# A change to a kernel

A Trainium2 kernel in raw Bass. Each change is traced through the code before it is run; then its result is given, and at the end why.

## The inputs

The reference program's inputs, by name, type and shape:

~~~text
x: float32 [32, 32, 512]
ctx_1024: float32 [32, 257, 512]
mask_Bx1xS2_if1: int32 [32, 1, 257]
L0_xattn_Wq: float32 [512, 512]
L0_xattn_bq: float32 [512]
L0_xattn_Wk: float32 [512, 512]
L0_xattn_bk: float32 [512]
L0_xattn_Wv: float32 [512, 512]
L0_xattn_bv: float32 [512]
L0_xattn_Wo: float32 [512, 512]
L0_xattn_bo: float32 [512]
L0_attn_qkv_weights: float32 [512, 1536]
L0_ffn_q_w: float32 [512, 512]
L0_ffn_q_b: float32 [512]
L0_ffn_k_w: float32 [512, 256]
L0_ffn_k_b: float32 [256]
L0_ffn_v_w: float32 [512, 256]
L0_ffn_v_b: float32 [256]
L0_ffn_o_w: float32 [512, 512]
L0_ffn_o_b: float32 [512]
L0_ffn_router_w: float32 [512, 8]
L0_ffn_router_b: float32 [8]
L0_ffn_w1: float32 [8, 512, 1024]
L0_ffn_b1: float32 [8, 1024]
L0_ffn_w2: float32 [8, 1024, 512]
L0_ffn_b2: float32 [8, 512]
L1_attn_Wq: float32 [2, 128, 512]
L1_attn_Wk: float32 [128, 512]
L1_attn_Wv: float32 [128, 512]
L1_attn_Wo: float32 [512, 256]
L1_ffn_router_w: float32 [8, 512]
L1_ffn_w1: float32 [8, 512, 2048]
L1_ffn_w2: float32 [8, 2048, 512]
~~~

## The kernel

This version passes the check below. Parts that the changes do not touch are left out, as marked.

~~~python
from contextlib import ExitStack
import numpy as np
import concourse.bass as bass
from concourse import mybir
F32 = mybir.dt.float32
F32R = mybir.dt.float32r
I32 = mybir.dt.int32
U32 = mybir.dt.uint32
ALU = mybir.AluOpType
ACT = mybir.ActivationFunctionType
X = mybir.AxisListType.X
ds = bass.ds
P = 128
B, S, D = 32, 32, 512
# ... lines 15 to 18 left out
NB = P // S
SL = 4
H, DH = 16, 32
G = 4
LAT, KPH = 256, 16
E = 8
ST = 2 * B * S // P + E - 1
F0, F1 = 1024, 2048
HS = 128
# ... lines 28 to 39 left out
def tables():
# ... lines 41 to 47 left out
    theta = np.float32(10000.0) ** (np.float32(-2.0) * np.arange(0, HS, 2, dtype=np.float32) / np.float32(HS))
# ... lines 49 to 75 left out
class Core:
    def __init__(self, nc, ctx, A):
        self.nc, self.A = nc, A
        self.sb = lambda name, shape, dt=F32: ctx.enter_context(nc.sbuf_tensor(name, shape, dt))
        self.x = self.sb("x", [P, T, D])
        self.rows = self.sb("rows", [P, T, D])
# ... lines 82 to 88 left out
        dram = lambda name, rows: nc.dram_tensor(name, [rows, D], F32, kind="Internal").ap()
        self.rows_out = dram("rows_out", (T + 1) * P)
        self.sums = [dram(f"sums{n}", (T + 1) * P) for n in range(2)]
        self.v_last = nc.dram_tensor("v_last", [B, D], F32, kind="Internal").ap()
# ... lines 93 to 95 left out
def phase_cross0(nc, core):
# ... lines 97 to 100 left out
    with ExitStack() as ctx:
        sb = lambda name, shape, dt=F32: ctx.enter_context(nc.sbuf_tensor("c0_" + name, shape, dt))
        sem = semaphores(nc, ctx, "c0_")
        pb = lambda name, banks: ctx.enter_context(nc.psum_tensor("c0_" + name, [P, banks, 512], F32))
        wq, wo = sb("wq", [P, K, D]), sb("wo", [P, K, D])
        wk, wv = core.rows[:, 0:K, :], core.rows[:, K:2 * K, :]
        wkh, wkl, wvh, wvl = (sb(n, [P, K, D], F32R) for n in ("wkh", "wkl", "wvh", "wvl"))
        zero = sb("zero", [P, D])
        bq, bk = sb("bq", [P, G]), sb("bk", [P, G])
        bv, bo = sb("bv", [P, D]), sb("bo", [P, D])
# ... lines 111 to 118 left out
        xn = sb("xn", [P, D])
# ... lines 120 to 122 left out
        v = sb("v", [P, 2, 2, D])
        vlast = sb("vlast", [B, D])
# ... lines 125 to 129 left out
        o = sb("o", [P, D])
        oT = sb("oT", [P, K, P])
        KV = pb("KV", 3)
        SC = pb("SC", 2)
# ... lines 134 to 170 left out
        def _(sp):
# ... lines 172 to 204 left out
            for spare in (core.rows_out, *core.sums):
# ... lines 206 to 256 left out
        def _(dve):
# ... lines 258 to 296 left out
            dve.tensor_tensor(klast[:].rearrange("p b g -> p g b"), SC[:, 0, 0:G * B].rearrange("p (g b) -> p g b", g=G),
# ... lines 298 to 307 left out
            def tile(j, first=False, last=False):
# ... lines 309 to 313 left out
                for b in range(NB):
                    i, s = NB * j + b, b % 2
                    more = not (last and b == NB - 1)
                    for hf in range(2):
                        heads = slice(2 * hf, 2 * hf + 2)
                        dve.drain()
                        dve.wait_ge(scores_ready, 2 * i + hf + 1)
                        dve.scalar_tensor_tensor(sm[:, s, heads, :], SC[:, :, 0:SK], float(DH) ** -0.5,
# ... lines 322 to 324 left out
                        dve.tensor_reduce(nmax[:, s, heads], sm[:, s, heads, :], X, ALU.max, negate=True)\
# ... lines 326 to 360 left out
        def _(act):
# ... lines 362 to 365 left out
            def copy_t(out, u, bank):
                act.wait_ge(t_ready, u)
                act.activation(out, TB[:, bank, 0:out.free_size()], ACT.Copy).then_inc(t_free[bank], 1)
            def high_ctx(r, loads, slot, e):
                act.wait_ge(ctx_in[r], 16 * loads)
                act.activation(ctxh[:, slot, :, e, :], raw[:, r], ACT.Copy).then_inc(ctx_high, 1)
            act.wait_ge(wk_in, 16)
            act.activation(wkh[:], wk, ACT.Copy).then_inc(w_high, 1)
# ... lines 374 to 376 left out
            act.activation(wvh[:], wv, ACT.Copy).then_inc(w_high, 1)
# ... lines 378 to 410 left out
        def _(pe):
            def free(bank, v):
# ... lines 413 to 418 left out
            def make_q(v):
                free(0, v)
# ... lines 421 to 435 left out
            def scores(i, b, hf):
                pe.wait_ge(masked, 2 * i + hf + 1)
                pe.sem_inc(scores_begun, 1)
                for g in range(G):
                    for r in range(2 * hf, 2 * hf + 2):
                        rows = slice(S * r, S * r + S)
                        op = pe.matmul(SC[S * g:S * g + S, r % 2, 0:SK], qT[rows, g, b, :], kT[rows, b // 2, b % 2, g, :],
# ... lines 443 to 458 left out
            for g in range(G):
                for k in range(K):
                    op = pe.matmul(SC[:, 0, B * g:B * g + B], wk[:, k, P * g:P * g + P], lastT[:, k, :],
# ... lines 462 to 467 left out
            def turn(j, n):
                free(n % 2, USES // 2 * j + n // 2)
# ... lines 470 to 475 left out
            def output(j, n):
                turn(j, n)
                free(0, USES // 2 * j + (n - 1) // 2 + 1)
# ... lines 479 to 486 left out
            def tile(j, first=False, last=False):
                for b in range(NB):
                    i, s = NB * j + b, b % 2
                    slot = (b // 2 + 1) % 2
                    keys, values = not (last and b >= 2), not (last and b == NB - 1)
# ... lines 492 to 516 left out
                    if values:
# ... lines 518 to 526 left out
                    if values:
# ... lines 528 to 547 left out
def phase_self0(nc, core):
    A, x, tab = core.A, core.x, core.tab
    with ExitStack() as ctx:
# ... lines 551 to 554 left out
        CHUNKS = ("Q", "K", "V", "LQK", "LV", "OUT")
        DEEP = {c: K for c in CHUNKS} | {"OUT": 2}
        WIDE = {c: D for c in CHUNKS} | {"LV": LAT}
        raw = {c: sb("raw" + c, [P, DEEP[c], WIDE[c]]) for c in CHUNKS}
        high = {c: sb("high" + c, [P, DEEP[c], WIDE[c]], F32R) for c in CHUNKS}
        low = {c: sb("low" + c, [P, DEEP[c], WIDE[c]], F32R) for c in CHUNKS}
        latb, latob = sb("latb", [P, LC]), sb("latob", [P, D])
# ... lines 562 to 564 left out
        xn = [sb(f"xn{n}", [P, D]) for n in range(2)]
        xh, xl = ([sb(f"{a}{n}", [P, K, P], F32R) for n in range(2)] for a in ("xh", "xl"))
        qT, kn, vn = sb("qT", [P, H, 32]), sb("kn", [P, D]), sb("vn", [P, D])
# ... lines 568 to 575 left out
        SC = [ctx.enter_context(nc.psum_tensor(f"s0_SC{n}", [P, 512], F32)) for n in range(2)]
        PV = ctx.enter_context(nc.psum_tensor("s0_PV", [P, 512], F32))
        PIECES = {c: K if c in "QKV" else 1 for c in CHUNKS}
        chunk_in = {c: [sem(f"in{c}{i}") for i in range(PIECES[c])] for c in CHUNKS}
        chunk_high, chunk_low = {c: sem("high" + c) for c in CHUNKS}, {c: sem("low" + c) for c in CHUNKS}
        biases_in, mhalf_set, rows_stored = sem("biases_in"), sem("mhalf_set"), sem("rows_stored")
        var_ready, rstd_ready, xn_ready, xh_ready = ([sem(f"{a}{n}") for n in range(2)] for a in ("var_ready", "rstd_ready", "xn_ready", "xh_ready"))
        made, free = ([sem(f"{a}{n}") for n in range(5)] for a in ("made", "free"))
# ... lines 584 to 590 left out
        BANK = {"Q": 0, "K": 1, "V": 2, "XT1": 3, "LQK": 4, "LV": 0, "AOT": 1, "XT0": 2, "OUT": 3, "LG": 1, "ROWST": 4}
        ORDER = (("Q", 0), ("K", 0), ("V", 0), ("XT1", 1), ("LQK", 1), ("AOT", 2), ("XT0", -1), ("LV", 1), ("OUT", 2), ("LG", 4), ("ROWST", 3))
        LAST_ORDERS = {T + 1: (("LG", 4), ("ROWST", 3), ("AOT", 2), ("LG", 3), ("OUT", 2)), T + 2: (("ROWST", 3), ("LG", 3))}
        PERIODS = range(-1, T + 1)
        place, counts = {}, [0] * 5
        for j in range(-1, T + 3):
            for name, lag in LAST_ORDERS.get(j, ORDER):
                if 0 <= j - lag < T:
                    counts[BANK[name]] += 1
                    place[name, j - lag] = (BANK[name], counts[BANK[name]])
        def bank(name, t):
            return R[:, place[name, t][0], :]
        def wait_made(eng, name, t):
            eng.wait_ge(made[place[name, t][0]], place[name, t][1])
        def wait_read(eng, name, t):
            eng.wait_ge(free[place[name, t][0]], place[name, t][1])
        def piece(a, c, i):
            return a[c][:, i:i + 1, :] if PIECES[c] > 1 else a[c][:]
        def is_tile(t):
            return 0 <= t < T
        block = ctx.enter_context(nc.Block())
        @block.sync
        def _(sp):
            for c in ("Q", "K", "V"):
                n = "QKV".index(c)
                for k in range(K):
                    sp.dma_start(raw[c][:, k, :], A["wqkv"][P * k:P * k + P, D * n:D * n + D]).then_inc(chunk_in[c][k], 16)
# ... lines 618 to 629 left out
        def _(pool):
# ... lines 631 to 636 left out
            def low_chunk(c):
                pool.wait_ge(chunk_high[c], 1)
                pool.tensor_tensor(piece(low, c, 0), piece(raw, c, 0), piece(high, c, 0).bitcast(F32), ALU.subtract).then_inc(chunk_low[c], 1)
# ... lines 640 to 650 left out
        def _(dve):
            by_head = lambda a: a.rearrange("p (h k) -> p h k", h=H)
            flat = lambda a: a.rearrange("p h k -> p (h k)")
# ... lines 654 to 667 left out
            def low_x(n, t):
                dve.wait_ge(xh_ready[n], t + 1)
                dve.tensor_tensor(xl[n][:].rearrange("p k n -> p (k n)"), bank(f"XT{n}", t),
                                  xh[n][:].rearrange("p k n -> p (k n)").bitcast(F32), ALU.subtract)\
                   .then_inc(free[place[f"XT{n}", t][0]], 1)
            def low_chunk(c, first=0, last=K):
                for i in range(first, last):
                    dve.wait_ge(chunk_high[c], i + 1)
                    dve.tensor_tensor(piece(low, c, i), piece(raw, c, i), piece(high, c, i).bitcast(F32), ALU.subtract)\
                       .then_inc(chunk_low[c], 1)
            def add_heads(t):
                dve.wait_ge(pv_made[0], t + 1)
                dve.drain()
                dve.tensor_tensor(hm[:], by_head(PV[:]), ri[0][:].unsqueeze(2).to_broadcast([P, H, DH]), ALU.mult).then_inc(heads_read, 1)
                dve.drain()
                dve.tensor_tensor(x[:, t, :], x[:, t, :], flat(hm[:]), ALU.add)
                variance(1, t)
            def query_T(t):
                wait_made(dve, "Q", t)
                dve.transpose(flat(qT[:]), bank("Q", t)).then_inc(free[place["Q", t][0]], 1)
            def latent_heads(t):
                dve.wait_ge(pv_made[1], t + 1)
                dve.drain()
                dve.tensor_tensor(ao[:].rearrange("p (h k) -> p h k", h=H), PV[:, 0:LAT].rearrange("p (h k) -> p h k", h=H),
                                  ri[1][:].unsqueeze(2).to_broadcast([P, H, KPH]), ALU.mult).then_inc(ao_ready, 1)
            def latent_query_key(t):
# ... lines 694 to 699 left out
                dve.tensor_tensor(lkn[:], bank("LQK", t)[:, LAT:2 * LAT], latb[:, LAT:2 * LAT], ALU.add)\
                   .then_inc(free[place["LQK", t][0]], 1)
                dve.drain()
                dve.transpose(flat(lqT[:]), flat(qpad[:]))
                dve.transpose(lkT[:], lkn[:]).then_inc(lqT_ready, 1)
            def latent_value(t):
                wait_made(dve, "LV", t)
                dve.tensor_tensor(lvn[:], bank("LV", t)[:, 0:LAT], latb[:, 2 * LAT:LC], ALU.add).then_inc(free[place["LV", t][0]], 1)
            def shift0(t):
                dve.wait_ge(sc_made[0], t + 1)
                dve.scalar_tensor_tensor(sm[0][:], by_head(SC[0][:]), float(DH) ** -0.5,
# ... lines 711 to 715 left out
            def shift1(t):
                dve.wait_ge(sc_made[1], t + 1)
                dve.tensor_reduce(nm[1][:], by_head(SC[1][:]), X, ALU.max, negate=True)
                dve.drain()
                dve.tensor_tensor(sm[1][:], by_head(SC[1][:]), nm[1][:].unsqueeze(2).to_broadcast([P, H, S]), ALU.add)\
                   .then_inc(shifted[1], 1)
            def exps(n, t):
                dve.wait_ge(exp_done[n], t + 1)
                dve.transpose(flat(pT[n][:]), flat(sm[n][:])).then_inc(pT_ready[n], 1)
# ... lines 725 to 727 left out
            def low_ao(t):
                dve.wait_ge(aoh_ready, t + 1)
                dve.tensor_tensor(aol[:].rearrange("p k n -> p (k n)"), bank("AOT", t)[:, 0:LAT],
                                  aoh[:].rearrange("p k n -> p (k n)").bitcast(F32), ALU.subtract).then_inc(free[place["AOT", t][0]], 1)
            def output(t):
                wait_made(dve, "OUT", t)
                dve.tensor_tensor(core.rows[:, t, :], bank("OUT", t), latob[:], ALU.add).then_inc(free[place["OUT", t][0]], 1)
            def logits(t):
                wait_made(dve, "LG", t)
                dve.tensor_tensor(lg[:, t, :], bank("LG", t)[:, 0:E], rb[:], ALU.add).then_inc(free[place["LG", t][0]], 1)
            for j in PERIODS:
# ... lines 739 to 777 left out
                if is_tile(j - 4):
                    logits(j - 4)
                if is_tile(j - 1):
                    exps(1, j - 1)
            logits(T - 3)
            latent_heads(T - 1)
            low_ao(T - 1)
            logits(T - 2)
            output(T - 1)
            logits(T - 1)
# ... lines 788 to 799 left out
        def _(act):
            def high_chunk(c, first=0, last=None):
                for i in range(first, last or PIECES[c]):
                    act.wait_ge(chunk_in[c][i], 16)
                    act.activation(piece(high, c, i), piece(raw, c, i), ACT.Copy).then_inc(chunk_high[c], 1)
            def copy(name, t, out):
                wait_made(act, name, t)
                act.activation(out, bank(name, t), ACT.Copy).then_inc(free[place[name, t][0]], 1)
            def high_x(n, t):
                wait_made(act, f"XT{n}", t)
                act.activation(xh[n][:].rearrange("p k n -> p (k n)"), bank(f"XT{n}", t), ACT.Copy).then_inc(xh_ready[n], 1)
            def high_ao(t):
                wait_made(act, "AOT", t)
                act.activation(aoh[:].rearrange("p k n -> p (k n)"), bank("AOT", t)[:, 0:LAT], ACT.Copy).then_inc(aoh_ready, 1)
# ... lines 814 to 816 left out
            def rows_T(t):
                wait_made(act, "ROWST", t)
                act.activation(rowsT[:].rearrange("p k n -> p (k n)"), bank("ROWST", t), ACT.Copy).then_inc(free[place["ROWST", t][0]], 1)
            for j in PERIODS:
                if is_tile(j):
                    if j == 0:
                        high_chunk("V")
                    copy("K", j, kn[:])
                    copy("V", j, vn[:])
# ... lines 826 to 843 left out
                if is_tile(j - 3):
                    rows_T(j - 3)
            rows_T(T - 2)
            high_ao(T - 1)
            rows_T(T - 1)
# ... lines 849 to 851 left out
        def _(pe):
            def open_bank(name, t):
                b, n = place[name, t]
                if n > 1:
                    pe.wait_ge(free[b], n - 1)
            def transposes(name, t, src, count):
# ... lines 858 to 860 left out
                op.then_inc(made[place[name, t][0]], 1)
            def project(name, t, i, x_high, x_low, low_ready):
# ... lines 863 to 869 left out
                if i < 2 * deep:
                    op = pe.matmul(out, x_high[:, i // 2, :], (low, high)[i % 2][name][:, i // 2, :], start=(i == 0), stop=False)
                else:
                    op = pe.matmul(out, x_low[:, i - 2 * deep, :], high[name][:, i - 2 * deep, :], start=False, stop=(i == 3 * deep - 1))
                if i == 3 * deep - 1:
                    op.then_inc(made[place[name, t][0]], 1)
            def self_project(name, t, i):
                if name == "Q" and i == 0:
                    pe.wait_ge(xh_ready[0], t + 1)
                project(name, t, i, xh[0], xl[0], lambda: wait_read(pe, "XT0", t))
            def latent_project(name, t, i):
                if name == "LQK" and i == 0:
                    pe.wait_ge(xh_ready[1], t + 1)
                project(name, t, i, xh[1], xl[1], lambda: wait_read(pe, "XT1", t))
# ... lines 884 to 887 left out
            def heads(out, w, h, lhs, rhs, done):
                for b in range(NB):
                    rows = slice(S * b, S * b + S)
                    op = pe.matmul(out[rows, w * h:w * h + w], lhs[rows, h, :], rhs(rows), start=(h == 0), stop=(h == H - 1),
                                   skip_group_check=True)
                if h == H - 1:
                    op.then_inc(done, 1)
            def scores(t, h):
# ... lines 896 to 900 left out
                heads(SC[0], 32, h, qT, lambda rows: kn[rows, 32 * h:32 * h + 32], sc_made[0])
            def sums(t, h):
                if h == 0:
                    wait_read(pe, "V", t)
                    pe.wait_ge(pT_ready[0], t + 1)
                    if t > 1:
                        pe.wait_ge(ao_ready, t - 1)
                heads(PV, 32, h, pT[0], lambda rows: vn[rows, 32 * h:32 * h + 32], pv_made[0])
            def latent_scores(t, h):
# ... lines 910 to 913 left out
                heads(SC[1], 32, h, lqT, lambda rows: lkT[rows, 32 * (h // 2):32 * (h // 2) + 32], sc_made[1])
            def latent_sums(t, h):
# ... lines 916 to 919 left out
                heads(PV, KPH, h, pT[1], lambda rows: lvn[rows, KPH * h:KPH * h + KPH], pv_made[1])
            def logits(t):
                open_bank("LG", t)
                wait_read(pe, "ROWST", t)
                for k in range(K):
                    op = pe.matmul(bank("LG", t)[:, 0:E], rowsT[:, k, :], rw[:, k, :], start=(k == 0), stop=(k == K - 1))
                op.then_inc(made[place["LG", t][0]], 1)
            def rows_T(t):
                wait_read(pe, "OUT", t)
                transposes("ROWST", t, core.rows[:, t, :], K)
# ... lines 930 to 932 left out
            def x_T(n, t):
                pe.wait_ge(xn_ready[n], t + 1)
                transposes(f"XT{n}", t, xn[n], K)
            for j in PERIODS:
# ... lines 937 to 939 left out
                if is_tile(j - 1):
                    for h in range(H):
                        sums(j - 1, h)
# ... lines 943 to 951 left out
                if is_tile(j - 1):
                    x_T(1, j - 1)
# ... lines 954 to 961 left out
                if is_tile(j + 1):
                    x_T(0, j + 1)
# ... lines 964 to 972 left out
                if is_tile(j - 4):
                    if j == 4:
                        pe.wait_ge(biases_in, BIASES)
                    logits(j - 4)
                if is_tile(j - 3):
                    rows_T(j - 3)
            logits(T - 3)
            rows_T(T - 2)
# ... lines 981 to 983 left out
            logits(T - 2)
            for i in range(6):
                out_project(T - 1, i)
            rows_T(T - 1)
            logits(T - 1)
def phase_mixture(nc, core, n, F, biased, eps, scale, prefetch=None, out=None):
# ... lines 990 to 997 left out
    with ExitStack() as ctx:
# ... lines 999 to 1014 left out
        if biased:
            b1 = sb("b1", [P, E, NF])
            b2, b2r = sb("b2", [3 * 32, D]), sb("b2r", [3 * 32, D], F32R)
# ... lines 1018 to 1020 left out
        w2h, w2l = sb("w2h", [P, NF, D], F32R), sb("w2l", [P, NF, D], F32R)
# ... lines 1022 to 1027 left out
        values = hl if n else sb("values", [P, 2 * T, 3 * ST + 1], F32R)
        lane_hot = (hh[:, 0:T, :], hh[:, T:2 * T, :]) if n else (hh[:, 0:T, :], hl[:, 0:T, :])
        tile_hot = core.rows[:, 7, 0:2 * T * ST].rearrange("p (i m) -> p i m", m=ST)
        row_told, gate_told = values[:, 0:2 * T, 0:ST + 1], values[:, 0:2 * T, ST + 1:3 * ST + 1]
        token_hot = w1l[:, 0, 0:T * P].rearrange("p (t n) -> p t n", n=P)
        yh, yl = w1h[:, 0, 0:D], w1h[:, 1, 0:D]
# ... lines 1034 to 1087 left out
        def _(sp):
# ... lines 1089 to 1093 left out
            def loads(e, first):
                for q in range(PIECES):
# ... lines 1096 to 1103 left out
                    if first and q == RING - 1:
                        sp.dma_start(core.sums[n][0:T * P, :].rearrange("(t p) d -> p t d", p=P), x[:]).then_inc(sums_set, 16)
# ... lines 1106 to 1111 left out
            for t in range(T):
                sp.dma_start(x[:, t, :], core.sums[n][P * t:P * t + P, :]).then_inc(x_in[t], 16)
# ... lines 1114 to 1119 left out
        def _(dve):
# ... lines 1121 to 1215 left out
            def splits(e, first):
                if not first:
                    before = dve.value_load(core.tiles_before[0:1, ds(e, 1)], min_val=0, max_val=ST)
                for q in range(PIECES):
                    is_w1, c, k = piece(q)
                    if is_w1:
                        high, low = (w[:, k:k + 2, 512 * c:512 * c + 512] for w in (w1h, w1l))
                    else:
                        high, low = (w[:, 4 * c + k:4 * c + k + 2, :] for w in (w2h, w2l))
# ... lines 1225 to 1229 left out
                    else:
                        dve.tensor_copy(high, stage[:, q % RING])
                        dve.drain()
                    dve.tensor_tensor(low, stage[:, q % RING], high.bitcast(F32), ALU.subtract).then_inc(split, 1)
# ... lines 1234 to 1259 left out
        def _(pool):
# ... lines 1261 to 1270 left out
            def scatter(m):
# ... lines 1272 to 1276 left out
                pool.indirect_dma_start(core.sums[n], bass.IndirectOffsetOnAxis(ap=core.row_of[:, m:m + 1], axis=0),
# ... lines 1278 to 1305 left out
        def _(act):
            def high_x(m):
                act.wait_ge(xT_made, m + 1)
                act.activation(xh[:].rearrange("p k n -> p (k n)"), XP[:, 0, :], ACT.Copy).then_inc(xh_made, 1)
            def copy_x(m):
                act.wait_ge(xT_made, m + 1)
                act.activation(xf, XP[:, 0, :], ACT.Copy).then_inc(xf_made, 1)
            def ahead(m, c, e):
# ... lines 1314 to 1316 left out
                act.activation(h[c % 2], HP[:, c % 2, :], ACT.Copy).then_inc(h_copied, 1)
                if opens_next(m, c):
                    high_x(m + 1)
            def middle(m, c, e):
# ... lines 1321 to 1330 left out
                act.activation(hh[:, 4 * c:4 * c + 4, :].rearrange("p k n -> p (k n)"), g[c % 2], ACT.Copy).then_inc(hh_made, 1)
            def end(m, c, e):
                if c == NC - 1 and isinstance(m, int) and m == ST - 1:
                    act.wait_ge(token_hot_made, 1)
                    act.wait_ge(y_part, NC * m + 2 * NC)
                    act.activation(yh, YP[:, 0, :], ACT.Copy, scale=core.gate_of[:, m:m + 1]).then_inc(yh_made, 1)
                elif c == NC - 1:
# ... lines 1338 to 1341 left out
                    act.activation(y, YP[:, 0, :], ACT.Copy, scale=core.gate_of[:, ds(m, 1)]).then_inc(y_copied, 1)
            act.sem_inc(y_copied, 1)
            for q in range(RING):
                is_w1, c, k = piece(q)
                act.wait_ge(piece_in[q], 16)
                act.activation(w1h[:, k:k + 2, 512 * c:512 * c + 512], stage[:, q], ACT.Copy).then_inc(first_high, 1)
            if biased:
                for c in range(2):
                    act.wait_ge(mixT_made, c + 1)
                    act.activation(mixT[:, 4 * c:4 * c + 4, :].rearrange("p t n -> p (t n)"), TP[0:96, c, :], ACT.Copy)\
# ... lines 1352 to 1358 left out
        def _(pe):
            flat = lambda a: a.rearrange("p t e -> p (t e)")
            pe.wait_ge(picked, 1)
            pe.matmul(RP[:, 0, 0:TE + E], tab("before"), flat(scan[0][:, 4:4 + T + 1, :]), start=True, stop=False)
            pe.wait_ge(scanned, 1)
            pe.matmul(RP[:, 0, 0:TE + E], tab("ones"), flat(scan[3][:, 3:3 + T + 1, :]), start=False, stop=True).then_inc(counted, 1)
# ... lines 1365 to 1378 left out
            def rows_T(m):
                pe.wait_ge(rows_in, 16 * m + 16)
                for k in range(K):
                    op = pe.transpose(XP[:, 0, P * k:P * k + P], xg[:, P * k:P * k + P], tab("ident"))
                op.then_inc(xT_made, 1)
            def ahead(m, c, e):
                if opens_next(m, c):
                    rows_T(m + 1)
# ... lines 1387 to 1424 left out
            rows_T(0)
# ... lines 1426 to 1439 left out
class ContextInputs:
    def __init__(self, nc, ctx, A):
# ... lines 1442 to 1444 left out
        self.wqkv, self.wo, self.rw = sb("wqkv", [P, K, 4 * HS]), sb("wo", [P, 2, D]), sb("rw", [P, K, E])
        self.ctxl = sb("ctxl", [3 * B, D])
# ... lines 1447 to 1452 left out
    def load(self, sp):
        for t, a in ((self.wqkv, "wqkv1"), (self.wo, "wo1"), (self.rw, "rw1")):
            sp.dma_start(t[:], self.A[a].rearrange("(k p) n -> p k n", p=P)).then_inc(self.weights_in, 16)
        for i in range(3):
            sp.dma_start(self.ctxl[B * i:B * i + B, :], self.A["ctx"].rearrange("b k d -> b (k d)")[:, (SK - 1) * D:SK * D])\
# ... lines 1458 to 1461 left out
def phase_layer1(nc, core, inputs):
    A, x, tab = core.A, core.x, core.tab
    with ExitStack() as ctx:
        sb = lambda name, shape, dt=F32: ctx.enter_context(nc.sbuf_tensor("l1_" + name, shape, dt))
        sem = semaphores(nc, ctx, "l1_")
        W3 = 3 * HS
        FAR_T, FAR_N = 3, 3
        flat = lambda a: a.rearrange("p k n -> p (k n)")
# ... lines 1470 to 1472 left out
        ctxn = [sb(f"ctxn{n}", [P, NB, 2, D]) for n in range(FAR_N)]
        mhalf = sb("mhalf", [P, 1])
        stats, mv, veps, rstd = ([sb(f"{a}{n}", [P, w]) for n in range(3)] for a, w in (("stats", 6), ("mv", 2), ("veps", 1), ("rstd", 1)))
        wqkvh, wqkvl, woh, wol = (sb(n, shape, F32R) for n, shape in (("wqkvh", [P, K, 4 * HS]), ("wqkvl", [P, K, 4 * HS]),
                                                                     ("woh", [P, 2, D]), ("wol", [P, 2, D])))
        xn, xT0 = [sb(f"xn{n}", [P, D]) for n in range(2)], sb("xT0", [P, K, P])
# ... lines 1479 to 1481 left out
        lastT, ctxl3 = sb("lastT", [3 * B, P], F32R), sb("ctxl3", [3 * B, D], F32R)
        fm, fs, fi, ex = sb("fm", [P, 1]), sb("fs", [P, 1]), sb("fi", [P, 1]), sb("ex", [P, D])
        t1, t2, r = sb("t1", [P, W3]), sb("t2", [P, W3]), sb("r", [P, W3])
        v = [sb(f"v{n}", [P, HS]) for n in range(2)]
        rT, sm, pT = sb("rT", [P, 3, P]), sb("sm", [P, 2, P]), sb("pT", [P, 2, P])
        nm, rs, ri = sb("nm", [P, 2]), sb("rs", [P, 2]), sb("ri", [P, 2])
        o, rowsT = sb("o", [P, 2, HS]), sb("rowsT", [P, K, P])
        oh, ol = sb("oh", [P, 2, P], F32R), sb("ol", [P, 2, P], F32R)
        lg, lmax, lsum, linv = sb("lg", [P, T, E]), sb("lmax", [P, T]), sb("lsum", [P, T]), sb("linv", [P, T])
        R = ctx.enter_context(nc.psum_tensor("l1_R", [P, 8, 512], F32))
        weights_in = inputs.weights_in
        WEIGHTS = 16 * 6
        ctxT_in, ctxn_in = [sem(f"ctxT_in{t}") for t in range(T)], [sem(f"ctxn_in{t}") for t in range(T)]
        mhalf_set, rows_stored = sem("mhalf_set"), sem("rows_stored")
        var_ready, rstd_ready, xn_ready = ([sem(f"{a}{n}") for n in range(3)] for a in ("var_ready", "rstd_ready", "xn_ready"))
        made, free = ([sem(f"{a}{n}") for n in range(8)] for a in ("made", "free"))
        lsl_ready, fmax, fexp, r_made, shifted, exp_done = (
# ... lines 1499 to 1512 stand in the diff
                if 0 <= j - lag < (EARLY if name in ("ROWST", "LG") else T)]
        for name, t in uses + list(TAIL):
            b = (0 if t > EARLY and t % 2 == 0 else 5) if name in ("ROWST", "LG") else BANK[name]
            counts[b] += 1
            place[name, t] = (b, counts[b])
        def bank(name, t):
            return R[:, place[name, t][0], :]
        def wait_made(eng, name, t):
            eng.wait_ge(made[place[name, t][0]], place[name, t][1])
        def wait_read(eng, name, t):
            eng.wait_ge(free[place[name, t][0]], place[name, t][1])
        def is_tile(t):
            return 0 <= t < T
        block = ctx.enter_context(nc.Block())
        @block.sync
        def _(sp):
# ... lines 1529 to 1540 left out
            for t in range(T - FAR_T):
                wait_made(sp, "LS", t)
                load_ctxT(t + FAR_T)
                wait_made(sp, "LO", t)
# ... lines 1545 to 1550 left out
        def _(pool):
# ... lines 1552 to 1557 left out
            for j in PERIODS:
                if j == 0:
# ... lines 1560 to 1563 left out
                    for i, (low, raw, high) in enumerate(((wqkvl, wqkv, wqkvh), (wol, wo, woh))):
                        pool.wait_ge(w_high, i + 2)
                        pool.tensor_tensor(low[:], raw[:], high[:].bitcast(F32), ALU.subtract).then_inc(w_low, 1)
# ... lines 1567 to 1575 left out
        def _(dve):
# ... lines 1577 to 1586 left out
            def norm0(t):
                variance(0, t)
                if t > 0:
                    wait_made(dve, "XT0", t - 1)
                normed(0, t, xn[0][:])
            def low_x(t):
                dve.wait_ge(xh_ready, t + 1)
                dve.tensor_tensor(flat(xl[:]), bank("XT1", t), flat(xh[:]).bitcast(F32), ALU.subtract).then_inc(free[place["XT1", t][0]], 1)
            def low_o(t):
                dve.wait_ge(oh_ready, t + 1)
                dve.tensor_tensor(flat(ol[:]), bank("OT", t)[:, 0:2 * P], flat(oh[:]).bitcast(F32), ALU.subtract)\
                   .then_inc(free[place["OT", t][0]], 1)
            def last_score(t):
                wait_read(dve, "LS", t)
# ... lines 1601 to 1609 left out
            def feature_max(t):
                wait_made(dve, "LO", t)
                dve.tensor_reduce(fm[:], bank("LO", t), X, ALU.max, negate=True).then_inc(fmax, 1)
            def feature_softmax(t):
                dve.wait_ge(fexp, t + 1)
                dve.reciprocal(fi[:], fs[:])
                dve.drain()
                dve.scalar_tensor_tensor(x[:, t, :], ex[:], fi[:, 0:1], x[:, t, :], ALU.mult, ALU.add)
                variance(1, t)
            def rotate(t):
                wait_made(dve, "QKV", t)
                q = bank("QKV", t)[:, 0:W3]
                pair = lambda a: a.rearrange("p (h i c) -> p h i c", h=3, c=2)
                wide = lambda name: tab(name).rearrange("p (i c) -> p i c", c=2).unsqueeze(1)
                dve.tensor_tensor(t1[:].rearrange("p (h i) -> p h i", h=3), q.rearrange("p (h i) -> p h i", h=3),
                                  tab("cos").unsqueeze(1).to_broadcast([P, 3, HS]), ALU.mult)
                for c in range(2):
                    dve.tensor_tensor(pair(t2[:])[:, :, :, c], pair(q)[:, :, :, 1 - c],
# ... lines 1628 to 1634 stand in the diff
                                         tab("block_causal").unsqueeze(1).to_broadcast([P, 2, P]), ALU.mult, ALU.add)\
                   .then_inc(free[place["SC", t][0]], 1)
                dve.drain()
                dve.tensor_reduce(nm[:], sm[:], X, ALU.max, negate=True).then_inc(shifted, 1)
            def heads(t):
                dve.wait_ge(exp_done, t + 1)
                dve.reciprocal(ri[:], rs[:])
                wait_made(dve, "PV", t)
                dve.drain()
                dve.tensor_tensor(o[:], bank("PV", t)[:, 0:2 * HS].rearrange("p (h c) -> p h c", h=2),
                                  ri[:].unsqueeze(2).to_broadcast([P, 2, HS]), ALU.mult).then_inc(free[place["PV", t][0]], 1)
            def add_output(t):
                wait_made(dve, "WO", t)
                dve.tensor_tensor(x[:, t, :], x[:, t, :], bank("WO", t), ALU.add).then_inc(free[place["WO", t][0]], 1)
            def logits(t):
                wait_made(dve, "LG", t)
                dve.tensor_copy(lg[:, t, :], bank("LG", t)[:, 0:E]).then_inc(free[place["LG", t][0]], 1)
            norm0(0)
            for j in PERIODS:
                if is_tile(j - 3):
                    add_output(j - 3)
                if is_tile(j):
# ... lines 1657 to 1675 stand in the diff
                    logits(j - 3)
                if is_tile(j - 1):
                    softmax(j - 1)
                if is_tile(j):
# ... lines 1680 to 1703 stand in the diff
            dve.tensor_reduce(lmax[:], lg[:], X, ALU.max, negate=True)
            dve.drain()
            dve.tensor_tensor(lg[:], lg[:], wide8(lmax), ALU.add).then_inc(lshift, 1)
            dve.wait_ge(lexp, 1)
            dve.tensor_reduce(lsum[:], lg[:], X, ALU.add)
            dve.drain()
            dve.reciprocal(linv[:], lsum[:])
            dve.drain()
            dve.tensor_tensor(core.probs[:], lg[:], wide8(linv), ALU.mult)
        @block.scalar
        def _(act):
            def copy(name, t, out, w):
                wait_made(act, name, t)
                act.activation(out, bank(name, t)[:, 0:w], ACT.Copy).then_inc(free[place[name, t][0]], 1)
            def high(name, t, out, w, ready):
                wait_made(act, name, t)
                act.activation(out, bank(name, t)[:, 0:w], ACT.Copy).then_inc(ready, 1)
            def scores(t):
                wait_made(act, "LS", t)
                act.activation(ls[:], bank("LS", t)[:, 0:SK], ACT.Copy, scale=float(D) ** -0.5).then_inc(free[place["LS", t][0]], 1)
            def scores_T(t):
                wait_made(act, "LT", t)
                act.activation(lastT[:], bank("LT", t)[0:3 * B, 2 * P:3 * P], ACT.Copy)
                act.activation(flat(lT[:]), bank("LT", t)[:, 0:2 * P], ACT.Copy).then_inc(free[place["LT", t][0]], 1)
            def feature_exp(t):
                act.wait_ge(fmax, t + 1)
                act.activation(ex[:], bank("LO", t), ACT.Exp, bias=fm[:, 0:1], accum_out=fs[:, 0:1]).then_inc(free[place["LO", t][0]], 1)
                act.drain()
                act.sem_inc(fexp, 1)
            def exps(t):
                act.wait_ge(shifted, t + 1)
                for hd in range(2):
                    act.activation(sm[:, hd, :], sm[:, hd, :], ACT.Exp, bias=nm[:, hd:hd + 1], accum_out=rs[:, hd:hd + 1])
                act.drain()
# ... lines 1738 to 1752 stand in the diff
                    act.wait_ge(weights_in, WEIGHTS)
                    act.activation(ctxl3[:], ctxl[:], ACT.Copy).then_inc(w_high, 1)
                if j == 0:
                    act.activation(flat(wqkvh[:]), flat(wqkv[:]), ACT.Copy).then_inc(w_high, 1)
                    act.activation(flat(woh[:]), flat(wo[:]), ACT.Copy).then_inc(w_high, 1)
                if 0 <= j - 3 < EARLY:
# ... lines 1759 to 1780 stand in the diff
        @block.tensor
        def _(pe):
            def open_bank(name, t):
                b, n = place[name, t]
                if n > 1:
                    pe.wait_ge(free[b], n - 1)
            def done(name, t, op):
                op.then_inc(made[place[name, t][0]], 1)
            def transposes(name, t, src, count):
                open_bank(name, t)
                for k in range(count):
                    op = pe.transpose(bank(name, t)[:, P * k:P * k + P], src[:, P * k:P * k + P], tab("ident"))
# ... lines 1793 to 1807 left out
            def x_T(n, t):
                pe.wait_ge(xn_ready[n], t + 1)
                transposes(f"XT{n}", t, xn[n], K)
            def scores(t):
                open_bank("LS", t)
                wait_read(pe, "XT0", t)
# ... lines 1814 to 1818 left out
                for k in range(K):
                    for b in range(NB):
                        rows = slice(S * b, S * b + S)
                        op = pe.matmul(bank("LS", t)[rows, 0:SK], xT0[:, k, rows], ctxT[t % FAR_T][:, b, k, 0:SK],
                                       start=(k == 0), stop=(k == K - 1))
                done("LS", t, op)
            def scores_T(t):
                open_bank("LT", t)
                wait_read(pe, "LS", t)
                for k in range(2):
                    pe.transpose(bank("LT", t)[:, P * k:P * k + P], ls[:, P * k:P * k + P], tab("ident"))
                pe.wait_ge(lsl_ready, t + 1)
                done("LT", t, pe.transpose(bank("LT", t)[0:3 * B, 2 * P:3 * P], lsl[:], tab("ident")))
            def linear(t):
                open_bank("LO", t)
                wait_read(pe, "LT", t)
                if t == 0:
                    pe.wait_ge(last_split, 1)
                pe.matmul(bank("LO", t), lastT[:], ctxl3[:], start=True, stop=True, skip_group_check=True)
                pe.wait_ge(ctxn_in[t], 16 * NB)
                for k in range(2):
                    for b in range(NB):
                        rows = slice(S * b, S * b + S)
                        op = pe.matmul(bank("LO", t)[rows, :], lT[:, k, rows], ctxn[t % FAR_N][:, b, k, :], start=False, stop=(k == 1),
                                       skip_group_check=True)
                done("LO", t, op)
            def qkv(t):
# ... lines 1846 to 1848 left out
                split_product("QKV", t, (xh, xl), (wqkvh, wqkvl), K, "XT1")
            def rotated_T(t):
                pe.wait_ge(r_made, t + 1)
                transposes("RT", t, r, 3)
            def head_scores(t):
                open_bank("SC", t)
                wait_read(pe, "RT", t)
                for hd in range(2):
                    op = pe.matmul(bank("SC", t)[:, P * hd:P * hd + P], rT[:, hd, :], rT[:, 2, :], start=True, stop=True)
                done("SC", t, op)
            def exps_T(t):
                pe.wait_ge(exp_done, t + 1)
                transposes("PTT", t, flat(sm[:]), 2)
            def sums(t):
                open_bank("PV", t)
                wait_read(pe, "PTT", t)
                wait_read(pe, "QKV", t)
                for hd in range(2):
                    op = pe.matmul(bank("PV", t)[:, HS * hd:HS * hd + HS], pT[:, hd, :], v[t % 2][:], start=True, stop=True)
                done("PV", t, op)
            def heads_T(t):
                wait_read(pe, "PV", t)
                transposes("OT", t, flat(o[:]), 2)
            def out(t):
                pe.wait_ge(oh_ready, t + 1)
                if t == 0:
                    pe.wait_ge(w_low, 2)
                split_product("WO", t, (oh, ol), (woh, wol), 2, "OT")
            def rows_T(t):
                pe.wait_ge(xn_ready[2], t + 1)
                transposes("ROWST", t, core.rows[:, t, :], K)
            def logits(t):
                wait_read(pe, "ROWST", t)
                product("LG", t, [rowsT[:, k, :] for k in range(K)], [rw[:, k, :] for k in range(K)], E)
# ... lines 1883 to 1934 stand in the diff
    with ExitStack() as ctx:
        core = Core(nc, ctx, A)
        phase_cross0(nc, core)
        if stop >= 1:
            phase_self0(nc, core)
        if stop >= 2:
            with ExitStack() as early:
                inputs = ContextInputs(nc, early, A)
                phase_mixture(nc, core, 0, F0, True, 1e-8, 0.3, prefetch=inputs.load)
                if stop >= 3:
                    phase_layer1(nc, core, inputs)
        if stop >= 5:
# ... lines 1947 to 1957 left out
def layout(**inputs):
# ... lines 1959 to 1962 left out
    ctxT = np.zeros((B, D, SKP), ctx.dtype)
    ctxT[:, :, :SK] = ctx.transpose(0, 2, 1)
    heads = lambda w: w.reshape(w.shape[:-1] + (H, DH))[..., :KPH].reshape(w.shape[:-1] + (LAT,))
    d = {
        "tables": tables(),
        "x": c(a["x"].reshape(B * S, D)),
# ... lines 1969 to 1976 left out
        "lat_w": c(np.concatenate([heads(a["L0_ffn_q_w"]), a["L0_ffn_k_w"], a["L0_ffn_v_w"]], axis=1)),
        "lat_b": c(np.concatenate([heads(a["L0_ffn_q_b"]), a["L0_ffn_k_b"], a["L0_ffn_v_b"]])),
# ... lines 1979 to 1981 left out
        "wqkv1": c(np.concatenate([a["L1_attn_Wq"].reshape(2 * HS, D), a["L1_attn_Wk"], a["L1_attn_Wv"]], axis=0).T),
# ... lines 1983 to 1987 left out
def kernel(**inputs):
# ... lines 1989 to 1993 left out
    out = nc.dram_tensor("out", (B, S, D), F32, kind="ExternalOutput").ap()
# ... lines 1995 to 1997 left out
~~~

## The check

Each version is built for the chip and then run in the instruction-level simulator with its race detector on. The run must end, and the outputs must be finite and agree with the reference within bounds. A version can fail by a data race, a semaphore race, a deadlock, NaN or inf, wrong values, a read of memory that it has not written, or a refusal by the build. The simulator fills memory that was never written with NaN and refuses most reads of bytes that still belong to an earlier tile.

## Change 1, to the kernel above

~~~diff
--- before.py
+++ after.py
@@ -1499,14 +1499,14 @@
             sem(a) for a in ("lsl_ready", "fmax", "fexp", "r_made", "shifted", "exp_done"))
         lshift, lexp = sem("lshift"), sem("lexp")
         w_high, w_low, xh_ready, oh_ready, last_split = (sem(a) for a in ("w_high", "w_low", "xh_ready", "oh_ready", "last_split"))
-        BANK = {"LS": 0, "XT1": 1, "PTT": 2, "LT": 3, "XT0": 4, "QKV": 6, "PV": 2, "LO": 7, "OT": 1,
-                "RT": 3, "SC": 4, "WO": 6}
-        ORDER = (("LS", 0), ("XT1", 1), ("PTT", 2), ("XT0", -1), ("LT", 0), ("QKV", 1), ("ROWST", 3), ("PV", 2), ("LO", 0),
-                 ("OT", 2), ("RT", 1), ("LG", 3), ("WO", 2), ("SC", 1))
+        BANK = {"LS": 0, "XT0": 7, "XT1": 1, "PTT": 2, "LT": 3, "PV": 2, "QKV": 6, "OT": 1, "LO": 7,
+                "RT": 3, "WO": 6, "SC": 4}
+        ORDER = (("LS", 0), ("XT0", -1), ("XT1", 1), ("PTT", 2), ("LT", 0), ("PV", 2), ("QKV", 1), ("ROWST", 3), ("OT", 2),
+                 ("LO", 0), ("RT", 1), ("WO", 2), ("LG", 3), ("SC", 1))
         EARLY = 3
-        TAIL = (("XT1", 7), ("PTT", 6), ("ROWST", 3), ("QKV", 7), ("PV", 6), ("LG", 3), ("RT", 7), ("OT", 6), ("ROWST", 4),
-                ("SC", 7), ("WO", 6), ("LG", 4), ("PTT", 7), ("ROWST", 5), ("PV", 7), ("LG", 5), ("OT", 7), ("WO", 7),
-                ("ROWST", 6), ("LG", 6), ("ROWST", 7), ("LG", 7))
+        TAIL = (("XT1", 7), ("PTT", 6), ("ROWST", 3), ("PV", 6), ("QKV", 7), ("OT", 6), ("LG", 3), ("RT", 7), ("WO", 6),
+                ("ROWST", 4), ("SC", 7), ("LG", 4), ("ROWST", 5), ("PTT", 7), ("LG", 5), ("PV", 7), ("ROWST", 6), ("OT", 7),
+                ("LG", 6), ("WO", 7), ("ROWST", 7), ("LG", 7))
         PERIODS = range(-1, T)
         place, counts = {}, [0] * 8
         uses = [(name, j - lag) for j in PERIODS for name, lag in ORDER
@@ -1628,7 +1628,6 @@
                                       wide("sin")[:, :, :, c].to_broadcast([P, 3, HS // 2]), ALU.mult)
                 dve.drain()
                 dve.tensor_tensor(r[:], t1[:], t2[:], ALU.add).then_inc(r_made, 1)
-                dve.tensor_copy(v[t % 2][:], bank("QKV", t)[:, W3:W3 + HS]).then_inc(free[place["QKV", t][0]], 1)
             def softmax(t):
                 wait_made(dve, "SC", t)
                 dve.scalar_tensor_tensor(sm[:], bank("SC", t)[:, 0:2 * P].rearrange("p (h k) -> p h k", h=2), float(HS) ** -0.5,
@@ -1657,19 +1656,19 @@
                     last_score(j)
                 if is_tile(j - 1):
                     low_x(j - 1)
+                if is_tile(j - 2):
+                    heads(j - 2)
                 if is_tile(j - 3):
                     variance(2, j - 3)
                     normed(2, j - 3, core.rows[:, j - 3, :])
+                if is_tile(j - 1):
+                    rotate(j - 1)
+                if is_tile(j - 2):
+                    low_o(j - 2)
+                if is_tile(j):
+                    feature_max(j)
                 if is_tile(j + 2):
                     norm0(j + 2)
-                if is_tile(j - 1):
-                    rotate(j - 1)
-                if is_tile(j - 2):
-                    heads(j - 2)
-                if is_tile(j):
-                    feature_max(j)
-                if is_tile(j - 2):
-                    low_o(j - 2)
                 if is_tile(j):
                     feature_softmax(j)
                 if 0 <= j - 3 < EARLY:
@@ -1680,24 +1679,24 @@
                     normed(1, j, xn[1][:])
             add_output(5)
             low_x(7)
+            heads(6)
             variance(2, 5)
             normed(2, 5, core.rows[:, 5, :])
             rotate(7)
-            heads(6)
+            low_o(6)
             logits(3)
-            low_o(6)
             softmax(7)
             add_output(6)
+            logits(4)
             variance(2, 6)
             normed(2, 6, core.rows[:, 6, :])
-            logits(4)
+            logits(5)
             heads(7)
-            logits(5)
             low_o(7)
+            logits(6)
             add_output(7)
             variance(2, 7)
             normed(2, 7, core.rows[:, 7, :])
-            logits(6)
             logits(7)
             wide8 = lambda a: a[:].unsqueeze(2).to_broadcast([P, T, E])
             dve.drain()
@@ -1738,15 +1737,18 @@
                 act.sem_inc(exp_done, 1)
             def rows_T(t):
                 copy("ROWST", t, flat(rowsT[:]), D)
+            def values(t):
+                act.wait_ge(r_made, t + 1)
+                act.activation(v[t % 2][:], bank("QKV", t)[:, W3:W3 + HS], ACT.Copy).then_inc(free[place["QKV", t][0]], 1)
             for j in PERIODS:
                 if is_tile(j):
                     scores(j)
+                if is_tile(j + 1):
+                    copy("XT0", j + 1, flat(xT0[:]), D)
                 if is_tile(j - 1):
                     high("XT1", j - 1, flat(xh[:]), D, xh_ready)
                 if is_tile(j - 2):
                     copy("PTT", j - 2, flat(pT[:]), 2 * P)
-                if is_tile(j + 1):
-                    copy("XT0", j + 1, flat(xT0[:]), D)
                 if is_tile(j):
                     scores_T(j)
                 if j == -1:
@@ -1759,22 +1761,26 @@
                     rows_T(j - 3)
                 if is_tile(j - 2):
                     high("OT", j - 2, flat(oh[:]), 2 * P, oh_ready)
+                if is_tile(j - 1):
+                    values(j - 1)
+                if is_tile(j - 1):
+                    copy("RT", j - 1, flat(rT[:]), W3)
                 if is_tile(j):
                     feature_exp(j)
                 if is_tile(j - 1):
-                    copy("RT", j - 1, flat(rT[:]), W3)
                     exps(j - 1)
             high("XT1", 7, flat(xh[:]), D, xh_ready)
             copy("PTT", 6, flat(pT[:]), 2 * P)
             rows_T(3)
+            high("OT", 6, flat(oh[:]), 2 * P, oh_ready)
+            values(7)
             copy("RT", 7, flat(rT[:]), W3)
-            high("OT", 6, flat(oh[:]), 2 * P, oh_ready)
             rows_T(4)
             exps(7)
+            rows_T(5)
             copy("PTT", 7, flat(pT[:]), 2 * P)
-            rows_T(5)
+            rows_T(6)
             high("OT", 7, flat(oh[:]), 2 * P, oh_ready)
-            rows_T(6)
             rows_T(7)
             act.wait_ge(lshift, 1)
             act.activation(lg[:], lg[:], ACT.Exp).then_inc(lexp, 1)
@@ -1883,52 +1889,52 @@
             for j in PERIODS:
                 if is_tile(j):
                     scores(j)
+                if is_tile(j + 1):
+                    x_T(0, j + 1)
                 if is_tile(j - 1):
                     x_T(1, j - 1)
                 if is_tile(j - 2):
                     exps_T(j - 2)
-                if is_tile(j + 1):
-                    x_T(0, j + 1)
                 if is_tile(j):
                     scores_T(j)
+                if is_tile(j - 2):
+                    sums(j - 2)
                 if is_tile(j - 1):
                     qkv(j - 1)
                 if 0 <= j - 3 < EARLY:
                     rows_T(j - 3)
                 if is_tile(j - 2):
-                    sums(j - 2)
+                    heads_T(j - 2)
                 if is_tile(j):
                     linear(j)
+                if is_tile(j - 1):
+                    rotated_T(j - 1)
                 if is_tile(j - 2):
-                    heads_T(j - 2)
-                if is_tile(j - 1):
-                    rotated_T(j - 1)
+                    out(j - 2)
                 if 0 <= j - 3 < EARLY:
                     logits(j - 3)
-                if is_tile(j - 2):
-                    out(j - 2)
                 if is_tile(j - 1):
                     head_scores(j - 1)
             x_T(1, 7)
             exps_T(6)
             rows_T(3)
+            sums(6)
             qkv(7)
-            sums(6)
+            heads_T(6)
             logits(3)
             rotated_T(7)
-            heads_T(6)
+            out(6)
             rows_T(4)
             head_scores(7)
-            out(6)
             logits(4)
+            rows_T(5)
             exps_T(7)
-            rows_T(5)
+            logits(5)
             sums(7)
-            logits(5)
+            rows_T(6)
             heads_T(7)
+            logits(6)
             out(7)
-            rows_T(6)
-            logits(6)
             rows_T(7)
             logits(7)
 def build(nc, A, out, stop=5):
~~~

### Trace

1. The diff, hunk by hunk.
 - BANK, ORDER and TAIL: XT0 moves from bank 4 to bank 7, beside LO, and SC keeps bank 4 alone. PV and OT move ahead of QKV and LO; WO moves ahead of LG.
 - `rotate`: the DVE copy of QKV columns 384..511 into `v[t % 2]` goes, with its increment of `free[6]`.
 - DVE loop and tail: `heads`, `low_o` and `feature_max` move earlier, `norm0` later, and `logits` shift.
 - ACT: a new `values(t)` waits `r_made`, reads QKV, writes `v` and increments `free[6]`. Loop and tail are reordered.
 - PE: loop and tail are reordered.

2. Do `place` counts match PE issue order?
 - ORDER for period j is LS(j), XT0(j+1), XT1(j-1), PTT(j-2), LT(j), PV(j-2), QKV(j-1), ROWST(j-3), OT(j-2), LO(j), RT(j-1), WO(j-2), LG(j-3), SC(j-1).
 - The PE loop issues scores, x_T(0), x_T(1), exps_T, scores_T, sums, qkv, rows_T, heads_T, linear, rotated_T, out, logits, head_scores. The two are identical.
 - The TAIL sequence is XT1 7, PTT 6, ROWST 3, PV 6, QKV 7, OT 6, LG 3, RT 7, WO 6, ROWST 4, SC 7, LG 4, ROWST 5, PTT 7, LG 5, PV 7, ROWST 6, OT 7, LG 6, WO 7, ROWST 7, LG 7. The PE tail gives the same 22 entries in the same order.

3. Bank 7 by hand.
 - XT0(0)=1 at j=-1. Then XT0(1)=2 and LO(0)=3 at j=0, XT0(2)=4 and LO(1)=5 at j=1. Period 7 has only LO(7)=17.
 - `linear(0)` waits `free[7]` >= 2, met by ACT's copies of XT0(0) and XT0(1). `x_T(0, 2)` waits >= 3, which comes from `feature_exp(0)`.
 - DVE reads LO in `feature_max` and increments `fmax`; ACT waits for that before its own read and the release. No two engines are in bank 7 together.
 - SP's `wait_made(sp, "LO", t)` takes the new number from `place`, so it follows.

4. Is `xT0` overwritten while read? ACT copies XT0(j+1) into it while `scores(j)` is its reader. PE now issues `x_T(0, j+1)` after `scores(j)`. The Trainium skill's TensorE page says MATMULs complete in program order, so `made[7]` for XT0(j+1) implies that the readers are done. `xn[0]` is guarded by `wait_made(dve, "XT0", t - 1)` in `norm0`.

5. Does `values` race with DVE reads of bank 6?
 - `rotate` reads QKV into t1 and t2, then `dve.drain()`, then the add with `.then_inc(r_made, 1)`. ACT waits `r_made` >= t+1, so those reads have ended and no later DVE read of that use remains.
 - WO opens bank 6 only after `free[6]` counts QKV, which ACT now supplies. DVE's `add_output` releases WO, and QKV's next opening waits for that, so increments from two engines stay serial.
 - A PSUM read and an SBUF fp32 write of [128,128] is a legal ACT instruction.

6. Who protects `v`? `sums(t)` waits `wait_read(pe, "QKV", t)`, now completion of the ACT write. The overwrite of `v[t % 2]` follows `r_made` t+1, hence QKV(t) made, hence `sums(t-2)` complete on PE. Both directions hold.

7. Deadlock in a middle period, j=4.
 - DVE: add_output(1), last_score(4), low_x(3), heads(2), normed(2,1), rotate(3), low_o(2), feature_max(4), norm0(6), feature_softmax(4), logits(1), softmax(3), normed(1,4).
 - heads(2) needs PV(2). PE reaches it after LT(4), which needs `lsl_ready` from last_score(4), earlier on DVE. PV(2) also needs `free[6]` for QKV(2), from values(2) in period 3.
 - PE's QKV(3) needs low_x(3) and WO(1) released, both earlier. ROWST(1) needs normed(2,1), after heads(2) only. OT(2) needs heads(2).
 - ACT: OT(2), values(3), RT(3), feature_exp(4). values(3) waits on rotate(3), which waits only on QKV(3). RT(3) comes after LO(4) on PE, and LO needs nothing from RT.
 - WO(2) needs values(3) and low_o(2); low_o(2) needs `oh_ready`, issued before values(3) on ACT. No cycle forms.

8. `norm0(j+2)` now follows `feature_max(j)`. Could Pool be stuck on it?
 - At j=0, LO(0) waits `last_split`, whose producer is not printed; Pool's rstd code is not printed either. Pool's printed loop opens with `if j == 0:`, and the hidden remainder of that branch precedes the weight splits, so no norm0(2) work stands before it within that period.
 - The order of variances on DVE stays 2, 0, 1 per period, so a fixed service order still fits. XT0(1), which LT(0) and the `w_high` copies wait for, needs norm0(1) from period -1.

9. Other reused buffers.
 - `rs`: heads(j-2) reads it before softmax(j-1) raises `shifted`, so exps(j-1) comes later.
 - `o`: rewritten after PV(j-2), which PE issues after heads_T(j-3).
 - `pT`, `xh`, `oh`, `rT`: each copy waits for a transpose issued after the last reader.
 - `sm`: softmax(j-1) waits for SC(j-1), after exps_T(j-2).
 - `lT`, `lastT`: LT(j) comes after LO(j-1).
 - `ex` and `fm`: feature_max(j) follows feature_softmax(j-1), which waited `fexp`.
 - `xn[1]`: normed(1,j) follows LO(j) made, so XT1(j-1) has read it.
 - `r`: QKV(j-1) comes after RT(j-2).

10. Tail.
 - `rowsT` is rewritten for 4, 5, 6 and 7 only after LG 3, 4, 5 and 6 on PE.
 - DVE softmax(7) waits SC 7, behind WO 6 (values(7), low_o(6)) and ROWST 4 (ready since period 7, bank 0 freed by LS 7). All are satisfied earlier.
 - PTT 7 needs exps(7), which ACT runs before rows_T(5), while PE issues ROWST 5 first. ROWST 5 only needs `free[5]` from logits(3), earlier on DVE.
 - LG 5 comes before PV 7, matching DVE logits(5) before heads(7). ROWST 6 needs normed(2,6) and logits(4), both past. WO 7 needs low_o(7), issued before logits(6), and LG 6 precedes WO 7. `add_output(7)` then ends the chain.

11. Same-engine hazards on DVE: `variance(2, 6)` no longer sits directly behind `add_output(6)`; `add_output(7)` is still adjacent to `variance(2, 7)` in both versions, and the body of `variance` is left out. The moved `heads` drains after its reciprocal; `low_o` and `feature_max` read PSUM bytes, and what they take from other engines comes behind waits.

12. Weighing: no fault was found. The riskiest new access is ACT's read of QKV in `values`, closed by the drain before the `r_made` increment, with its `v` write closed by `wait_read(pe, "QKV", t)`. The residual doubt is Pool's hidden order around `norm0`. The forecast is a pass.

Verdict before the run: it passes the check (chance of passing: 91 in 100).

### Result

The version passed the check. It also gave the right result on a Trainium2 chip.

## Why change 1 passed

A near version failed with a data race:

~~~text
PsumBankConflict: PSUM bank conflict (core 0): Activation READ(l1_R) and the earlier DVE READ(l1_R) both use PSUM bank 6, partitions 0-31, and nothing orders them: the earlier instruction is DVE instruction #1017 and engine Activation is only synchronized with DVE instructions through #1014.
Prior Instruction I-8540 : DVE TensorTensor out=[dt.float32@l1_t2_set+1:[[384, 128], [2, 192]]] in=[dt.float32@l1_R_set+3072:[[4096, 128], [2, 192]], dt.float32@table_set+801:[[1319, 128], [0, 3], [2, 64]]] op=AluOpType.mult 
[cut]
~~~

From that version to this one:

~~~diff
--- before.py
+++ after.py
@@ -1739,5 +1739,5 @@
                 copy("ROWST", t, flat(rowsT[:]), D)
             def values(t):
-                wait_made(act, "QKV", t)
+                act.wait_ge(r_made, t + 1)
                 act.activation(v[t % 2][:], bank("QKV", t)[:, W3:W3 + HS], ACT.Copy).then_inc(free[place["QKV", t][0]], 1)
             for j in PERIODS:
@@ -1758,6 +1758,4 @@
                     act.activation(flat(wqkvh[:]), flat(wqkv[:]), ACT.Copy).then_inc(w_high, 1)
                     act.activation(flat(woh[:]), flat(wo[:]), ACT.Copy).then_inc(w_high, 1)
-                if is_tile(j - 1):
-                    values(j - 1)
                 if 0 <= j - 3 < EARLY:
                     rows_T(j - 3)
@@ -1765,4 +1763,6 @@
                     high("OT", j - 2, flat(oh[:]), 2 * P, oh_ready)
                 if is_tile(j - 1):
+                    values(j - 1)
+                if is_tile(j - 1):
                     copy("RT", j - 1, flat(rT[:]), W3)
                 if is_tile(j):
@@ -1773,6 +1773,6 @@
             copy("PTT", 6, flat(pT[:]), 2 * P)
             rows_T(3)
+            high("OT", 6, flat(oh[:]), 2 * P, oh_ready)
             values(7)
-            high("OT", 6, flat(oh[:]), 2 * P, oh_ready)
             copy("RT", 7, flat(rT[:]), W3)
             rows_T(4)
~~~

The easiest place to break was the split of bank 6. `rotate` on DVE still reads the QKV result for `t1` and `t2`, while the new ACT `values` reads the same bank for `v`. Both start from the QKV product, so two engines could read one bank at once. The Trainium skill's PSUM page counts two reads as a collision when bank and quadrant match, even at disjoint columns.

The line that keeps it right is `act.wait_ge(r_made, t + 1)`. `r_made` is raised by the add into `r`, behind `dve.drain()` and all of `rotate`'s QKV reads.

The near version had `wait_made(act, "QKV", t)` instead. That orders ACT behind PE's QKV product, but not behind `rotate`'s reads of it. Its message names bank 6, partitions 0-31, an Activation READ, and DVE instruction #1017, with ACT synchronized only through #1014. The DVE instruction writes `l1_t2_set+1` with step 2 and reads from `l1_R_set+3072`, which is 6 x 512: the c = 1 multiply of `rotate`. The rule is in both the message and the skill page.

Moving `values` after the OT copy alone would not order it behind `rotate` (not run). The old DVE copy in `rotate` needed no such wait, since one engine did all the reads. `free[6]` now comes from ACT after those reads, so WO still cannot open the bank early.

The trace in hindsight. Step 5 decided it: it put `values` behind the drained reads through `r_made`, the very edge the near version lacked. Step 6 rightly added the protection of `v`.

Step 3 is false at "LO(7)=17": bank 7 has 8 XT0 and 8 LO uses, XT0(7)=14, LO(6)=15, LO(7)=16. Its closing order is unaffected. Step 10 is false at "ROWST 5 only needs `free[5]`": `rows_T` also waits `xn_ready[2]` >= 6, from `normed(2, 5, ...)`, earlier on DVE, so no cycle follows.

Step 8 is too wide at "the `w_high` copies": the `ctxl3` copy, which also raises `w_high`, is issued at j=-1, before ACT's copy of XT0(1), and only the two weight copies at j=0 come behind it. Its conclusion about `norm0(1)` stands. Step 8 also rested on left-out Pool lines, and step 11 on the unseen body of `variance`. The simulator pass and the right result on the chip settle the doubt about Pool's order for this build.

To carry over. When one of several PSUM reads moves from DVE to ACT, check that it is ordered against the remaining DVE reads of that bank (here it waits for the last of them), and not merely behind the matmul that filled it, because two reads in one bank and quadrant also collide.
